# A change to a kernel

A Trainium2 kernel in raw Bass. Each change is traced through the code before it is run; then its result is given, and at the end why.

## The inputs

From the reference program:

~~~python
kernel_name = 'mk_perceiver_d1_seqx_r2_f82b91'
~~~

The reference program's inputs, by name, type and shape:

~~~text
x: float32 [16, 64, 512]
ctx_1024: float32 [16, 1601, 512]
mask_1x1xSxS2_if1: int32 [1, 1, 64, 1601]
L0_xattn_w_q: float32 [512, 512]
L0_xattn_b_q: float32 [512]
L0_xattn_w_k: float32 [512, 512]
L0_xattn_b_k: float32 [512]
L0_xattn_w_v: float32 [512, 512]
L0_xattn_b_v: float32 [512]
L0_xattn_w_o: float32 [512, 512]
L0_xattn_b_o: float32 [512]
L0_attn_wq: float32 [512, 512]
L0_attn_bq: float32 [512]
L0_attn_wk: float32 [512, 512]
L0_attn_bk: float32 [512]
L0_attn_wv: float32 [512, 512]
L0_attn_bv: float32 [512]
L0_attn_wo: float32 [512, 512]
L0_attn_bo: float32 [512]
L0_attn_rot_cos: float32 [2048, 16]
L0_attn_rot_sin: float32 [2048, 16]
L0_ffn_w_gate: float32 [2048, 512]
L0_ffn_w_up: float32 [2048, 512]
L0_ffn_w_down: float32 [512, 2048]
~~~

## The kernel

This version passes the check below. Parts that the changes do not touch are left out, as marked.

~~~python
from contextlib import ExitStack
import numpy as np
import concourse.bass as bass
import concourse.mybir as mybir
P = 128
B, S, D = 16, 64, 512
H, DK = 16, 32
S2 = 1601
FF = 2048
NC = D // DK
FFN_W = FF * D // 128
KC = D // P
ROWS = B * S
RT = ROWS // P
GROUPS = [range(0, RT // 2), range(RT // 2, RT)]
TILE_AT = [2 * (p % 4) + p // 4 for p in range(RT)]
G = D // P
PAIRS = H // 2
CH = -(-S2 // P)
S2P = S2 + S2 % 2
SB = 4
SW = -(-S2P // (2 * SB)) * 2
# ... lines 23 to 27 left out
TILE_OFF = [P * sum(TILE_CHUNKS[:j]) for j in range(TILES)]
TILE_COLS = [min(S2P, TILE_OFF[j] + P * TILE_CHUNKS[j]) - TILE_OFF[j] for j in range(TILES)]
# ... lines 30 to 50 left out
BANK = 512
# ... lines 52 to 55 left out
QSCALE = float(DK) ** -0.5
# ... lines 57 to 66 left out
class Ring:
    def __init__(self, banks, engines):
        self.banks, self.engines = banks, engines
    def bank(self, n):
# ... lines 71 to 73 left out
def build(nc, x, ctx, mask, xw_q, xb_q, xw_k, xb_k, xw_v, xb_v, xw_o, xb_o,
          aw_q, ab_q, aw_k, ab_k, aw_v, ab_v, aw_o, ab_o, rot_c, rot_s,
          w_gate, w_up, w_down, out):
    with ExitStack() as whole:
        def sem(name):
            return whole.enter_context(nc.semaphore(name))
        PS = whole.enter_context(nc.psum_tensor("PS", [P, 8, BANK], F32))
# ... lines 81 to 83 left out
        class Area:
            def __init__(self, start, end=size):
                self.at, self.end = start, end
            def put(self, name, shape, dt=F32):
                n = int(np.prod(shape[1:])) * (2 if dt == BF16 else 4)
                t = nc.alloc_sbuf_tensor_at(name, shape, dt, offset=base + self.at)
                self.at += -(-n // 32) * 32
                assert self.at <= self.end, (name, self.at, self.end)
                return t
# ... lines 93 to 95 left out
        featT = fixed.put("featT", [P, KC, ROWS])
# ... lines 97 to 124 left out
        pre = Area(turns_at, after_turns)
        x_n_at = pre.at
        x_n = pre.put("x_n", [P, RT, D])
        x_lo = Area(x_n_at).put("x_lo", [P, RT, KC, P], F32R)
        w_raw_at = [pre.at, pre.at + 4 * KC * D]
        w_raw = [pre.put(f"w_raw{i}", [P, KC, D]) for i in range(2)]
        wq_lo, wq_hi = (Area(at).put(n, [P, KC, D], F32R) for n, at in zip(("wq_lo", "wq_hi"), w_raw_at))
        rest = Area(after_turns)
        x_hi = rest.put("x_hi", [P, RT, KC, P], F32R)
        stat, mv = rest.put("stat", [P, RT, 6]), rest.put("mv", [P, RT, 2])
        rt_ = [rest.put(f"rt{i}", [P, RT]) for i in range(5)]
        two = Area(fixed.at, after_tiles)
        aw_at = two.at
        aw = {n: two.put("aw_" + n, [P, KC, D]) for n in ("xo", "v", "q", "k")}
        bias_at = two.at
        bias_rep = {n: two.put("bias_" + n, [P, D]) for n in ("xo", "v", "o")}
        bq_c, bk_c, bq_s = (two.put(n, [P, NC]) for n in ("bq_c", "bk_c", "bq_s"))
        rc, rs, qgain = (two.put(n, [P, 1]) for n in ("rc", "rs", "qgain"))
        rsq = two.put("rsq", [P, 2])
        st2, mv2 = two.put("st2", [P, RT, 6]), two.put("mv2", [P, RT, 2])
        r2 = [two.put(f"r2_{i}", [P, RT]) for i in range(5)]
        wpart = two.put("wpart", [P, 3, 4])
        wsum, wtot, wmean, wscale = (two.put(n, [P, 3]) for n in ("wsum", "wtot", "wmean", "wscale"))
        ident_b = two.put("ident_b", [P, P], BF16)
        late = Area(two.at)
        aw_out = Area(aw_at).put("aw_out", [P, KC, D])
        v2_at = late.at
        v2 = late.put("v2", [P, 2, B // 2, H // 2, DK + 1])
        vst_at = late.at
        vst = [late.put(f"vst{i}", [P, D]) for i in range(2)]
        h_sb_at = late.at
        h_sb = late.put("h_sb", [P, RT, D])
        q2_at = late.at
        q2 = late.put("q2", [P, ROWS // 4, NC])
        k2_at = late.at
        k2 = late.put("k2", [P, ROWS // 4, NC])
        raw_at = late.at
# ... lines 162 to 177 stand in the diff
            there = Area(v2_at + u * 4 * (B // 2) * (H // 2) * (DK + 1), vst_at)
            oT.append(there.put(f"oT{u}", [P, KC, ROWS // 2]))
            there = Area(k2_at + u * 2 * ROWS // 4 * NC, k2_at + (u + 1) * 2 * ROWS // 4 * NC)
            hqT.append(there.put(f"hqT{u}", [P, KC, ROWS // 2], BF16))
            hq += [there.put(f"hq{p}", [P, D], BF16) for p in GROUPS[u]]
        ffn = Area(raw_at, raw_at + 4 * FFN_W)
        gated = [ffn.put(f"gated{i}", [P, FF]) for i in range(2)]
        gq = [ffn.put(f"gq{i}", [P, FF], BF16) for i in range(2)]
        gqT = [ffn.put(f"gqT{i}", [P, FF // P, P], BF16) for i in range(2)]
# ... lines 187 to 219 left out
        OB = 3
# ... lines 221 to 248 left out
        def split_products(pe, psum, pairs, ready=None):
            n = len(pairs)
            for i, (lh, ll, rh, rl) in enumerate(pairs):
# ... lines 252 to 255 left out
                last = pe.matmul(psum, ll, rh, start=False, stop=(i == n - 1))
            return last
        def pe_fill(pe, b, s, n, first=False, part_ready=None):
# ... lines 259 to 265 left out
            bank = bank_of(s, n)
            if kind == "k":
                g = HG * (1 - s) + i
                gs = slice(g * P, (g + 1) * P)
                mm = split_products(pe, PS[:, bank, 0:TILE_COLS[j]], [
                    (wk_hi[:, k, gs], wk_lo[:, k, gs], c_hi[j][:, k, :], c_lo[j][:, k, :]) for k in range(KC)], part_ready)
            else:
                m = chunk_rows(i)
                cs = slice((i - TILE_C0[j]) * P, (i - TILE_C0[j]) * P + m)
                mm = split_products(pe, PS[0:m, bank, :], [
                    (c_hi[j][:, k, cs], c_lo[j][:, k, cs], wv_hi[:, k, :], wv_lo[:, k, :]) for k in range(KC)])
            mm.then_inc(filled, 1)
        def pe_phase(pe, b, s, fills, rows=None):
# ... lines 279 to 285 left out
            def scores(n):
# ... lines 287 to 296 left out
                for i in range(4):
                    for h in range(HG):
                        rows = slice(DK * i, DK * i + DK)
                        mm = pe.matmul(PS[S * h:S * h + S, i, 0:SW], q_now[rows, s, h, :],
                                       kT[rows, HG * s + h, n * SW:(n + 1) * SW], start=True, stop=True)
                mm.then_inc(qk_done, 1)
            def turn(i):
# ... lines 304 to 309 left out
                for part in range(2):
                    for c in PARTS[part]:
                        for h in range(HG):
                            rows = slice(S * h, S * h + S)
                            at = (c - PARTS[part][0]) * S
                            mm = pe.transpose(PS[:, 2 * part + h, at:at + S], prob[i][rows, c * P:(c + 1) * P],
# ... lines 316 to 318 left out
            def weigh(h):
# ... lines 320 to 328 left out
                for c in range(CH):
                    m = chunk_rows(c)
                    for i in range(4):
                        mm = pe.matmul(PS[DK * i:DK * i + DK, OB, S * h:S * h + S],
# ... lines 333 to 377 left out
        def empty_fill(eng_name, eng, b, s, n, first=False):
# ... lines 379 to 383 left out
            if kind == "k":
# ... lines 385 to 387 left out
                dst, src = kT[:, g, TILE_OFF[j]:TILE_OFF[j] + TILE_COLS[j]], src[:, 0:TILE_COLS[j]]
                if eng_name == "act":
                    ins = eng.activation(dst, src, ACT.Identity, bias=bk_col[:, g:g + 1])
# ... lines 391 to 398 left out
        def split(eng_name, eng, b, j, first=False):
# ... lines 400 to 563 left out
        def empty_pre(name, eng, f):
# ... lines 565 to 569 left out
            if f[0] == "x":
                t = f[1]
                eng.wait_ge(x_hi_ready, t + 1)
                ins = eng.tensor_tensor(x_lo[:, t, :, :], src.rearrange("p (k c) -> p k c", k=KC),
                                        x_hi[:, t, :, :].bitcast(F32), ALU.subtract)
            else:
                _, g, h = f
                dst = featT[:, g, h * BANK:(h + 1) * BANK]
                if name == "act":
                    eng.wait_ge(bias_ready, 1)
                    ins = eng.activation(dst, src, ACT.Identity, scale=-QSCALE, bias=bq_neg[:, g:g + 1])
                else:
                    ins = eng.tensor_scalar(dst, src, bq_col[:, g:g + 1], -QSCALE, ALU.add, ALU.mult)
# ... lines 583 to 591 left out
        def layernorm_scale(dve, tiles, stat, mv, r, step, sqrt_sem):
            before, group = tiles[0], tiles[0] // len(tiles)
# ... lines 594 to 597 left out
            for t in tiles:
                ins = dve.bn_aggr(mv[:, t, :], stat[:, t, :])
            ins.then_inc(step, 1)
            dve.wait_ge(step, n + 1)
            dve.tensor_scalar(r[0][:, ts], mv[:, ts, 1], EPS, None, ALU.add).then_inc(step, 1)
            dve.wait_ge(sqrt_sem, group + 1)
            dve.reciprocal(r[2][:, ts], r[1][:, ts]).then_inc(step, 1)
            dve.wait_ge(step, n + 3)
            dve.tensor_tensor(r[3][:, ts], r[0][:, ts], r[2][:, ts], ALU.mult).then_inc(step, 1)
            dve.wait_ge(step, n + 4)
            dve.tensor_tensor(r[2][:, ts], r[1][:, ts], r[3][:, ts], ALU.add).then_inc(step, 1)
            dve.wait_ge(step, n + 5)
            dve.tensor_scalar(r[3][:, ts], r[2][:, ts], 0.5, None, ALU.mult).then_inc(step, 1)
# ... lines 611 to 613 left out
        def layernorm_sqrt(act, tiles, r, step, sqrt_sem):
            before, group = tiles[0], tiles[0] // len(tiles)
            ts = slice(before, before + len(tiles))
            act.wait_ge(step, before + group * LN_STEPS + len(tiles) + 2)
            act.activation(r[1][:, ts], r[0][:, ts], ACT.Sqrt).then_inc(sqrt_sem, 1)
# ... lines 619 to 624 stand in the diff
        ln2_step, ln2_sqrt, h_ready = sem("ln2_step"), sem("ln2_sqrt"), sem("h_ready")
        ln3_step, ln3_sqrt, h3_ready = sem("ln3_step"), sem("ln3_sqrt"), sem("h3_ready")
        gain_step = sem("gain_step")
        v_stored = [sem(f"v_stored{i}") for i in range(2)]
        terns_of = (tern_gate, tern_up, tern_down)
# ... lines 630 to 634 left out
        raw_loaded = [sem(f"raw_loaded_{n}") for n in ("gate", "up", "down")]
        wpart_ready, wsum_ready, wtot_ready, wmean_step = (
            sem(n) for n in ("wpart_ready", "wsum_ready", "wtot_ready", "wmean_step"))
        w_scaled, w_taken, tern_ready = sem("w_scaled"), sem("w_taken"), sem("tern_ready")
        ident_b_ready = sem("ident_b_ready")
        quant_step, rounded, quantised = (sem(n) for n in ("quant_step", "rounded", "quantised"))
        gquant_step, grounded, gquantised = (sem(n) for n in ("gquant_step", "grounded", "gquantised"))
        stored = sem("stored")
        SMALL_LOADS = [(bias_rep["xo"], xb_o), (bias_rep["v"], ab_v), (bias_rep["o"], ab_o), (bq_c, ab_q),
                       (bk_c, ab_k), (rc, rot_c), (rs, rot_s)]
# ... lines 645 to 657 stand in the diff
        for t in range(RT + 1):
            parts = [[(w, (t, n), e) for w, e in (("gate", "act"), ("up", "dve"))] if t < RT else []
                     for n in range(FF // BANK)]
            TAIL += parts[0] + parts[1] + parts[2]
            if t >= 1:
                TAIL += [("g", (t - 1, n), "act") for n in range(2)]
            TAIL += parts[3]
            if t >= 1:
                TAIL.append(("down", t - 1, "dve"))
            if t == 3:
                TAIL += [("x", p, "act") for p in GROUPS[1]]
        TAIL_ENGINES = [f[2] for f in TAIL]
        TAIL_BANKS = [4 + n % 4 if n < SHARED else 6 + n % 2 if n < ALONE else (n - ALONE) % 8
                      for n in range(len(TAIL))]
        at2 = {f[:2]: n for n, f in enumerate(TAIL)}
        KV_READ = fill_count(B - 1, 0, NF[0] - 1)
        VALUES_READ = fill_count(B - 1, 0, max(n for n in range(NF[0]) if FILLS[0][n][0] == "v"))
        STEPS = 2 * PAIRS
        OCT = H // 2
        def emptied2_by(n):
            e = TAIL_ENGINES[n]
            return emptied2[e], sum(x == e for x in TAIL_ENGINES[:n + 1])
# ... lines 680 to 687 left out
        def fill2(pe, kind, i, half=None):
            n = at2[(kind, i)]
            bank = PS[:, TAIL_BANKS[n], :]
            if half != 1:
                same = [m for m in range(n) if TAIL_BANKS[m] == TAIL_BANKS[n]]
                if same:
                    pe.wait_ge(*emptied2_by(same[-1]))
                elif TAIL_BANKS[n] >= FB0:
                    pe.wait_ge(*emptied_at(B - 1, max(o for o in range(NF[0]) if FB0 + ALL_BANKS[o] == TAIL_BANKS[n])))
            part = range(KC) if half is None else range(2 * half, 2 * half + 2)
            def chunks4(lhs, rhs):
                for k in part:
                    mm = pe.matmul(bank, lhs(k), rhs(k), start=(k == 0), stop=(k == KC - 1))
                return mm
            if kind == "y":
                if i == 0:
                    pe.wait_ge(aw_loaded["xo"], 16)
                if i == RT - 1:
                    pe.wait_ge(o_taken, B * G + 1)
                mm = chunks4(lambda k: featT[:, k, rows_of(i)], lambda k: aw["xo"][:, k, :])
            elif kind == "h":
                pe.wait_ge(h_ready, i + 1)
                for k in range(KC):
                    mm = pe.transpose(bank[:, k * P:(k + 1) * P], h_sb[:, i, k * P:(k + 1) * P], ident[:, :])
# ... lines 712 to 731 stand in the diff
                    pe.wait_ge(o2_taken, STEPS // 2 * (i // 4 + 1))
                for k in range(KC):
                    mm = pe.transpose(bank[:, k * P:(k + 1) * P], o_sb[:, i, k * P:(k + 1) * P], ident[:, :])
            elif kind == "z":
                if i == 0:
                    pe.wait_ge(aw_loaded["o"], 16)
                if i in (GROUPS[0][0], GROUPS[1][0]) and half != 1:
                    pe.wait_ge(*emptied2_by(at2[("o", i + len(GROUPS[0]) - 1)]))
                mm = chunks4(lambda k: oT[i // 4][:, k, half_rows(i)], lambda k: aw_out[:, k, :])
            elif kind == "x":
# ... lines 742 to 744 left out
                for k in range(KC):
                    mm = pe.transpose(bank.bitcast(BF16)[:, k * P:(k + 1) * P], hq[i][:, k * P:(k + 1) * P],
                                      ident_b[:, :])
            elif kind in ("gate", "up"):
# ... lines 749 to 752 left out
                if t in (GROUPS[0][0], GROUPS[1][0]) and m == 0:
                    pe.wait_ge(*emptied2_by(at2[("x", t + len(GROUPS[0]) - 1)]))
                mm = chunks4(lambda k: hqT[t // 4][:, k, half_rows(t)],
                             lambda k: w[:, k * FF + m * BANK:k * FF + (m + 1) * BANK])
            elif kind == "g":
                t, m = i
                pe.wait_ge(gquantised, t + 1)
                for c in range(8):
                    mm = pe.transpose(bank.bitcast(BF16)[:, c * P:(c + 1) * P],
                                      gq[t % 2][:, (8 * m + c) * P:(8 * m + c + 1) * P], ident_b[:, :])
            else:
                if i == 0:
                    pe.wait_ge(tern_ready, 12)
                pe.wait_ge(*emptied2_by(at2[("g", (i, 1))]))
                for c in range(FF // P):
                    mm = pe.matmul(bank, gqT[i % 2][:, c, :], tern_down[:, c * D:(c + 1) * D],
                                   start=(c == 0), stop=(c == FF // P - 1))
            if half != 0:
                mm.then_inc(filled2, 1)
        def pe_tail(pe):
# ... lines 773 to 781 stand in the diff
                        for i in range(2):
                            at = ((2 * u + i) * H + OCT * octet + hh) * 4
                            mm = pe.matmul(PS[S * i:S * i + S, j - j0, hh * S:hh * S + S],
                                           q2[DK * j:DK * j + DK, at:at + 4, :].rearrange("p r c -> p (r c)"),
                                           k2[DK * j:DK * j + DK, at:at + 4, :].rearrange("p r c -> p (r c)"),
                                           start=True, stop=True)
                mm.then_inc(s2_done, 1)
            def self_turn(st):
# ... lines 790 to 793 left out
                for q in range(4):
                    mm = pe.transpose(PS[:, 2 + st % 2, q * P:(q + 1) * P], src[:, q * P:(q + 1) * P], ident[:, :])
                mm.then_inc(turned2, 1)
            def self_weigh(st):
                u, octet, j = place(st)
                pe.wait_ge(pT2_ready, st + 1)
                if st == 0:
                    pe.wait_ge(v2_ones, 1)
                    for n in range(SHARED - 4, SHARED):
                        if TAIL_BANKS[n] in (4, 5):
                            pe.wait_ge(*emptied2_by(n))
                else:
                    pe.wait_ge(o2_taken, st)
                if st in (0, STEPS // 2):
                    pe.wait_ge(v2_loaded[u], 16 * RT)
                for q in range(4):
                    for par in range(2):
                        for i in range(2):
                            keys = slice(S * par, S * par + S)
                            mm = pe.matmul(PS[S * i:S * i + S, 4 + par, q * (DK + 1):(q + 1) * (DK + 1)],
                                           pT2[st % 2][keys, q, S * i:S * i + S],
                                           v2[keys, u, 2 * j + i, 4 * octet + q, :], start=True, stop=True)
                mm.then_inc(pv2_done, 1)
            def attend(u, fills):
                first, last = STEPS // 2 * u, STEPS // 2 * (u + 1) - 1
                self_scores(first // 2)
                fill2(pe, *fills[0], 0)
                for st in range(first, last + 1):
                    if st % 2 and st < last:
                        self_scores(st // 2 + 1)
# ... lines 824 to 847 stand in the diff
                fill2(pe, kind, i)
        def act_empty(act, kind, i):
            n = at2[(kind, i)]
            src = PS[:, TAIL_BANKS[n], :]
            act.wait_ge(filled2, n + 1)
# ... lines 853 to 864 stand in the diff
                    act.wait_ge(pv2_done, STEPS // 2)
                ins = act.activation(oT[i // 4][:, :, half_rows(i)], src.rearrange("p (k c) -> p k c", k=KC), ACT.Copy)
            elif kind == "x":
                ins = act.activation(hqT[i // 4][:, :, half_rows(i)],
                                     src.bitcast(BF16)[:, 0:D].rearrange("p (k c) -> p k c", k=KC), ACT.Copy)
            elif kind == "gate":
                t, m = i
                if t >= 2:
                    act.wait_ge(gquantised, t - 1)
                ins = act.activation(gated[t % 2][:, m * BANK:(m + 1) * BANK], src, ACT.Silu,
                                     scale=dq_gate[:, t:t + 1])
            else:
                t, m = i
                ins = act.activation(gqT[t % 2][:, 8 * m:8 * m + 8, :].rearrange("p c r -> p (c r)"),
                                     src.bitcast(BF16), ACT.Copy)
            ins.then_inc(emptied2["act"], 1)
# ... lines 881 to 889 stand in the diff
                first, last = STEPS // 2 * u, STEPS // 2 * (u + 1) - 1
                for st in range(first, last + 2):
                    if st <= last:
                        act.wait_ge(shifted2, st + 1)
                        act.activation(p2[st % 2][:, :, :], p2[st % 2][:, :, :], ACT.Exp).then_inc(exp2_done, 1)
                    if st > first:
                        t = st - 1
                        act.wait_ge(turned2, t + 1)
                        if t >= 2:
# ... lines 899 to 907 stand in the diff
            layernorm_sqrt(act, GROUPS[1], r2, ln2_step, ln2_sqrt)
            for q in range(4):
# ... lines 910 to 927 stand in the diff
                act_empty(act, "o", p)
            layernorm_sqrt(act, GROUPS[0], r2, ln3_step, ln3_sqrt)
            for p in GROUPS[0]:
                act_empty(act, "x", p)
            layernorm_sqrt(act, GROUPS[1], r2, ln3_step, ln3_sqrt)
            for n in range(at2[("gate", (0, 0))], len(TAIL)):
                if TAIL_ENGINES[n] == "act":
                    act_empty(act, *TAIL[n][:2])
        def pool_tail(pool):
            pool.wait_ge(aw_loaded["small"], SMALLS * 16)
            for t in range(RT):
                pool.wait_ge(x_again[t // 4], 16)
                pool.tensor_tensor(x_res[:, t, :], x_res[:, t, :], bias_rep["xo"][:, :], ALU.add).then_inc(xo_added, 1)
# ... lines 941 to 956 stand in the diff
        def dve_empty(dve, kind, i):
            n = at2[(kind, i)]
            src = PS[:, TAIL_BANKS[n], :]
            if kind == "y":
                dve.wait_ge(xo_added, i + 1)
            if kind == "v" and i >= 2:
                dve.wait_ge(v_stored[i % 2], 16 * (i // 2))
            if kind == "z":
                dve.wait_ge(o_added, i + 1)
            dve.wait_ge(filled2, n + 1)
# ... lines 967 to 976 stand in the diff
        def dve_tail(dve):
            def total_weights(i):
# ... lines 979 to 988 stand in the diff
                dve.wait_ge(w_scaled, 4 * i + q + 1)
                dve.tensor_scalar(terns_of[i][:, part], raw[:, part], -MAGIC, 1.0, ALU.add, ALU.min).then_inc(w_taken, 1)
                dve.wait_ge(w_taken, 4 * i + q + 1)
                dve.tensor_scalar(terns_of[i][:, part], terns_of[i][:, part], -1.0, None,
                                  ALU.max).then_inc(tern_ready, 1)
            def added_rows(first):
                return lambda p: dve.wait_ge(*emptied2_by(at2[(first, p)]))
            def normalise2(tiles):
                layernorm_scale(dve, tiles, st2, mv2, r2, ln2_step, ln2_sqrt)
                for p in tiles:
                    dve.tensor_scalar(h_sb[:, p, :], x_res[:, p, :], mv2[:, p, 0:1], r2[4][:, p:p + 1],
                                      ALU.subtract, ALU.mult).then_inc(h_ready, 1)
            normalise2(GROUPS[0])
            dve_empty(dve, "y", RT - 2)
            dve_empty(dve, "y", RT - 1)
            layernorm_moments(dve, GROUPS[1], added_rows("y"), x_res, st2, ln2_step)
            normalise2(GROUPS[1])
            dve.tensor_tensor(rsq[:, 0:1], rc[:, :], rc[:, :], ALU.mult).then_inc(gain_step, 1)
            dve.tensor_tensor(rsq[:, 1:2], rs[:, :], rs[:, :], ALU.mult).then_inc(gain_step, 1)
            dve.wait_ge(gain_step, 2)
# ... lines 1009 to 1025 stand in the diff
                sums = PS[:, 4:6, 0:4 * (DK + 1)].rearrange("p a (q d) -> p a q d", d=DK + 1)
                rl = rl2[:, st % 2, :].rearrange("p (a q) -> p a q", a=2)
                dve.reciprocal(rl, sums[:, :, :, DK]).then_inc(rl2_ready, 1)
                dve.wait_ge(rl2_ready, st + 1)
                o = o_sb[:, 4 * u + j, OCT * DK * octet:OCT * DK * (octet + 1)].rearrange(
                    "p (q a d) -> p a q d", a=2, d=DK)
                dve.tensor_tensor(o, sums[:, :, :, 0:DK], rl.unsqueeze(3).to_broadcast([P, 2, 4, DK]),
                                  ALU.mult).then_inc(o2_taken, 1)
            def attend(u):
                first, last = STEPS // 2 * u, STEPS // 2 * (u + 1) - 1
                for st in range(first, last + 1):
                    bank = PS[:, st % 2, :].rearrange("p (a k) -> p a k", k=S)
                    dve.wait_ge(s2_done, st // 2 + 1)
                    dve.tensor_reduce(m2[:, st % 2, :], bank, AX.X, ALU.max).then_inc(max2_ready, 1)
                    dve.wait_ge(max2_ready, st + 1)
                    if st >= 2:
                        dve.wait_ge(turned2, st - 1)
                    dve.tensor_tensor(p2[st % 2][:, :, :], bank, m2[:, st % 2, :].unsqueeze(2).to_broadcast([P, 8, S]),
# ... lines 1044 to 1065 stand in the diff
                dve.wait_ge(h3_ready, before + len(tiles))
                dve.tensor_reduce(am[:, ts], h3[:, ts, :], AX.X, ALU.max,
                                  apply_absolute_value=True).then_inc(quant_step, 1)
                dve.wait_ge(quant_step, base + 1)
# ... lines 1070 to 1072 left out
                dve.tensor_scalar(dq[:, ts], am[:, ts], 1.0 / 127.0, None, ALU.mult).then_inc(quant_step, 1)
                dve.wait_ge(quant_step, base + 4)
                dve.tensor_scalar(qs[:, ts], qs[:, ts], 127.0, None, ALU.mult).then_inc(quant_step, 1)
                dve.tensor_scalar(dq_gate[:, ts], dq[:, ts], wmean[:, 0:1], None, ALU.mult).then_inc(quant_step, 1)
                dve.tensor_scalar(dq_up[:, ts], dq[:, ts], wmean[:, 1:2], None, ALU.mult).then_inc(quant_step, 1)
                dve.wait_ge(quant_step, base + 7)
            def normalise3(tiles):
                for p in tiles:
                    dve.tensor_scalar(h3[:, p, :], x_res[:, p, :], mv2[:, p, 0:1], r2[4][:, p:p + 1],
                                      ALU.subtract, ALU.mult).then_inc(h3_ready, 1)
            def quantise(tiles):
                for p in tiles:
                    row = h3[:, p, :]
                    dve.tensor_scalar(row, row, qs[:, p:p + 1], MAGIC, ALU.mult, ALU.add).then_inc(rounded, 1)
                    dve.wait_ge(rounded, p + 1)
                    dve.tensor_scalar(hq[p][:, :], row, -MAGIC, 127.0, ALU.add, ALU.min).then_inc(quantised, 1)
            layernorm_moments(dve, GROUPS[0], added_rows("z"), x_res, st2, ln3_step)
            layernorm_scale(dve, GROUPS[0], st2, mv2, r2, ln3_step, ln3_sqrt)
            normalise3(GROUPS[0])
            row_scales(GROUPS[0])
# ... lines 1093 to 1100 stand in the diff
                kind, t, e = TAIL[n]
                if e != "dve":
                    continue
                src = PS[:, TAIL_BANKS[n], :]
                if kind == "down":
                    dve.wait_ge(filled2, n + 1)
                    dve.scalar_tensor_tensor(out=x_res[:, t, :], in0=src, scalar=dq2[:, t:t + 1],
                                             in1=x_res[:, t, :], op0=ALU.mult, op1=ALU.add).then_inc(emptied2["dve"], 1)
# ... lines 1109 to 1111 left out
                dve.wait_ge(*emptied2_by(at2[("gate", (t, i))]))
                dve.wait_ge(filled2, n + 1)
                dve.scalar_tensor_tensor(out=g, in0=src, scalar=dq_up[:, t:t + 1], in1=g, op0=ALU.mult,
                                         op1=ALU.mult).then_inc(emptied2["dve"], 1)
                if i == FF // BANK - 1:
                    row = gated[t % 2][:, :]
                    dve.wait_ge(*emptied2_by(n))
# ... lines 1119 to 1125 left out
                    dve.tensor_scalar(dq2[:, t:t + 1], am2[:, t:t + 1], wmean[:, 2:3], 1.0 / 127.0, ALU.mult,
                                      ALU.mult).then_inc(gquant_step, 1)
# ... lines 1128 to 1141 left out
        def sync_tail(sp):
            sp.wait_ge(filled, VALUES_READ)
            for name, src in (("xo", xw_o), ("v", aw_v)):
                sp.dma_start(aw[name][:, :, :], src).then_inc(aw_loaded[name], 16)
            sp.wait_ge(filled, KV_READ)
            for dst, src in SMALL_LOADS:
                sp.dma_start(dst[:, :], src).then_inc(aw_loaded["small"], 16)
            x_rows = x.rearrange("(j u p) d -> u p j d", u=2, p=P)
            for u in range(2):
                sp.dma_start(x_res[:, 4 * u:4 * u + 4, :], x_rows[u]).then_inc(x_again[u], 16)
            for name, src in (("q", aw_q), ("k", aw_k)):
                sp.dma_start(aw[name][:, :, :], src).then_inc(aw_loaded[name], 16)
            sp.wait_ge(o_taken, B * G + 1)
            sp.dma_start(raw[:, :], w_gate).then_inc(raw_loaded[0], 16)
            sp.wait_ge(filled2, at2[("y", RT - 1)] + 1)
            sp.dma_start(aw_out[:, :, :], aw_o).then_inc(aw_loaded["o"], 16)
            v_rows = v_scratch.rearrange("(t p) d -> t p d", p=P)
            v_keys = v_scratch.rearrange("r d -> (r d)").rearrange("(j u iq par t d) -> u par t j iq d",
                                                                   j=4, u=2, par=2, t=S, d=DK)
            def load_values(p):
                u, j = p // 4, p % 4
                sp.wait_ge(v_stored[p % 2], 16 * (p // 2 + 1))
                for par in range(2):
                    sp.dma_start(v2[S * par:S * par + S, u, 2 * j:2 * j + 2, :, 0:DK].rearrange("p i q d -> p (i q) d"),
                                 v_keys[u, par, :, j]).then_inc(v2_loaded[u], 16)
            for p in range(RT):
                sp.wait_ge(*emptied2_by(at2[("v", p)]))
                sp.dma_start(v_rows[TILE_AT[p]], vst[p % 2][:, :]).then_inc(v_stored[p % 2], 16)
                if p:
                    load_values(p - 1)
            load_values(RT - 1)
            for i in (1, 2):
                sp.wait_ge(w_taken, 4 * i)
                sp.dma_start(raw[:, :], RAW_WEIGHTS[i]).then_inc(raw_loaded[i], 16)
            out_rows = out.rearrange("(t p) d -> t p d", p=P)
            for t in range(RT):
                sp.wait_ge(*emptied2_by(at2[("down", t)]))
                sp.dma_start(out_rows[TILE_AT[t]], x_res[:, t, :]).then_inc(stored, 16)
            sp.wait_ge(stored, 16 * RT)
        block = whole.enter_context(nc.Block())
        @block.sync
        def _(sp):
            sp.dma_start(w_raw[0][:, 0:2, :], xw_k[:, 0:2, :]).then_inc(w_first, 16)
            cols = slice(TILE_OFF[2], TILE_OFF[2] + TILE_COLS[2])
            sp.dma_start(c_raw[2][:, 0:2, :], ctx[0, :, 0:2, cols]).then_inc(c_first, 16)
            sp.dma_start(w_raw[0][:, 2:4, :], xw_k[:, 2:4, :]).then_inc(w_loaded[0], 16)
            sp.dma_start(c_raw[2][:, 2:4, :], ctx[0, :, 2:4, cols]).then_inc(c_loaded[2], 16)
            for dst, src in ((bk_col, xb_k), (bv_col, xb_v), (bq_col, xb_q)):
                sp.dma_start(dst[:, :], src).then_inc(small_loaded, 16)
            load_tile(sp, 0, 0)
            load_tile(sp, 0, 1)
            sp.dma_start(w_raw[1][:, :, :], xw_v).then_inc(w_loaded[1], 16)
            load_tile(sp, 0, 3)
            sp.dma_start(x_n[:, :, :], x.rearrange("(t p) d -> p t d", p=P)).then_inc(x_loaded, 16)
            sp.wait_ge(w_lo_ready, 2)
            sp.wait_ge(w_hi_ready, 2)
            sp.dma_start(w_raw[0][:, :, :], xw_q).then_inc(w_loaded[0], 16)
            for half in range(2):
                sp.dma_start(nmask[64 * half:64 * half + 64, 0:S2].bitcast(I32), mask).then_inc(mask_loaded, 16)
            for b in range(B - 1):
                for j in TILE_ORDER:
                    sp.wait_ge(filled, fill_count(b, 0, TILE_LAST[j]))
# ... lines 1204 to 1206 left out
        def _(pool):
# ... lines 1208 to 1215 left out
            for i in range(4):
                ins = pool.memset(prob[i][:, S2W:CH * P], 0.0)
# ... lines 1218 to 1220 left out
        def _(act):
# ... lines 1222 to 1266 left out
        def _(dve):
# ... lines 1268 to 1334 left out
        def _(pe):
# ... lines 1336 to 1343 left out
            def turn_rows():
                for t in range(RT):
                    bank = pre_bank(pre_at[("x", t, 0)])
                    pe.wait_ge(x_normed, t + 1)
                    for k in range(KC):
                        mm = pe.transpose(PS[:, bank, k * P:(k + 1) * P], x_n[:, t, k * P:(k + 1) * P], ident[:, :])
                    mm.then_inc(pre_filled, 1)
            def queries(g):
                for h in range(2):
                    bank = pre_bank(pre_at[("q", g, h)])
# ... lines 1354 to 1360 left out
                    mm = split_products(pe, PS[:, bank, :].rearrange("p (t c) -> p t c", c=P), [
# ... lines 1362 to 1426 left out
~~~

## The check

Each version is built for the chip and then run in the instruction-level simulator with its race detector on. The run must end, and the outputs must be finite and agree with the reference within bounds. A version can fail by a data race, a semaphore race, a deadlock, NaN or inf, wrong values, a read of memory that it has not written, or a refusal by the build. The simulator fills memory that was never written with NaN and refuses most reads of bytes that still belong to an earlier tile.

## Change 1, to the kernel above

~~~diff
--- before.py
+++ after.py
@@ -162,16 +162,17 @@
         raw = late.put("raw", [P, FFN_W])
         tern_gate = late.put("tern_gate", [P, FFN_W], BF16)
         o_sb = late.put("o_sb", [P, RT, D])
+        m2, rl2 = (late.put(n, [P, 2, 8]) for n in ("m2", "rl2"))
+        ones = late.put("ones", [P, P])
         p2 = [Area(bias_at + i * 4 * D).put(f"p2_{i}", [P, 8, S]) for i in range(2)]
         over_v = Area(aw_at + 4 * KC * D, aw_at + 4 * KC * D * 2)
-        pT2 = [over_v.put(f"pT2_{i}", [P, 4, P]) for i in range(2)]
-        m2, rl2 = (over_v.put(n, [P, 2, 8]) for n in ("m2", "rl2"))
+        last_quarter = Area(aw_at + 4 * KC * D * 4 - 2 * FF, aw_at + 4 * KC * D * 4)
+        pT2 = [last_quarter.put(f"pT2_{i}", [P, 4, P]) for i in range(2)]
         am, qs, dq, dq_gate, dq_up, am2, qs2, dq2 = (
             over_v.put(n, [P, RT]) for n in ("am", "qs", "dq", "dq_gate", "dq_up", "am2", "qs2", "dq2"))
         terns = Area(aw_at + 4 * KC * D * 2, aw_at + 4 * KC * D * 4)
         tern_up = Area(h_sb_at, q2_at).put("tern_up", [P, FFN_W], BF16)
         tern_down = terns.put("tern_down", [P, FFN_W], BF16)
-        abs_down = Area(vst_at, h_sb_at).put("abs_down", [P, FF], BF16)
         h3 = Area(q2_at, k2_at).put("h3", [P, RT, D])
         oT, hqT, hq = [], [], []
         for u in range(2):
@@ -619,6 +620,7 @@
         aw_loaded = {n: sem("aw_loaded_" + n) for n in ("xo", "v", "q", "k", "o", "small")}
         xo_added = sem("xo_added")
         x_again = [sem(f"x_again{u}") for u in range(2)]
+        ones_there = sem("ones_there")
         o_added = sem("o_added")
         filled2 = sem("filled2")
         emptied2 = {"act": sem("emptied2_act"), "dve": sem("emptied2_dve")}
@@ -645,13 +647,15 @@
         SMALLS = len(SMALL_LOADS)
         v_scratch = nc.dram_tensor("v_scratch", [ROWS, D], F32).ap()
         RAW_WEIGHTS = (w_gate, w_up, w_down)
-        TAIL = [("y", p, "dve") for p in range(RT)]
-        for group in GROUPS:
-            TAIL += [("h", p, "act") for p in group] + [("v", p, "dve") for p in group]
-        TAIL += [("q", (0, n), "act") for n in range(4)] + [("k", (0, n), "dve") for n in range(4)]
+        TAIL = [("y", p, "dve") for p in range(RT)] + [("h", p, "act") for p in GROUPS[0]]
+        TAIL += [("v", p, "dve") for p in range(3)] + [("h", p, "act") for p in GROUPS[1]] + [("v", 3, "dve")]
+        TAIL += [("q", n, "act") for n in range(NC // 2)]
+        TAIL += [("k", n, "dve") for n in range(NC // 2)]
+        TAIL.insert(len(TAIL) - NC // 2 - 6, ("w", 0, "dve"))
+        TAIL.insert(len(TAIL) - 2, ("w", 1, "dve"))
         SHARED = len(TAIL)
-        TAIL += [("q", (1, n), "act") for n in range(4)] + [("k", (1, n), "dve") for n in range(4)]
-        TAIL += [("o", p, "act") for p in GROUPS[0]] + [("z", p, "dve") for p in GROUPS[0]]
+        TAIL += [("v", p, "dve") for p in GROUPS[1]]
+        TAIL += [("o", p, "act") for p in GROUPS[0]] + [("w", 2, "dve")] + [("z", p, "dve") for p in GROUPS[0]]
         ALONE = len(TAIL)
         TAIL += [("o", p, "act") for p in GROUPS[1]] + [("z", p, "dve") for p in GROUPS[1]]
         TAIL += [("x", p, "act") for p in GROUPS[0]]
@@ -712,20 +716,24 @@
             elif kind == "v":
                 if i == 0:
                     pe.wait_ge(aw_loaded["v"], 16)
-                if i in (GROUPS[0][0], GROUPS[1][0]):
+                if i in (GROUPS[0][0], GROUPS[1][0]) and half != 1:
                     pe.wait_ge(*emptied2_by(at2[("h", i + len(GROUPS[0]) - 1)]))
                 mm = chunks4(lambda k: featT[:, k, rows_of(i)], lambda k: aw["v"][:, k, :])
+            elif kind == "w":
+                pe.wait_ge(wsum_ready, i + 1)
+                pe.wait_ge(ones_there, 1)
+                mm = pe.matmul(bank[:, 0:1], ones[:, :], wsum[:, i:i + 1], start=True, stop=True)
             elif kind in ("q", "k"):
-                u, m = i
-                if i == (0, 0):
+                if i == 0:
                     pe.wait_ge(aw_loaded[kind], 16)
-                for cc in (range(4) if half is None else part):
-                    c = 4 * m + cc
+                    pe.wait_ge(*emptied2_by(at2[("h", RT - 1)]))
+                for cc in range(2):
+                    c = 2 * i + cc
                     for k in range(KC):
                         for j in range(4):
-                            mm = pe.matmul(bank[32 * j:32 * j + 32, cc * P:(cc + 1) * P],
+                            mm = pe.matmul(bank[32 * j:32 * j + 32, cc * 256:cc * 256 + 256],
                                            aw[kind][:, k, DK * c:DK * c + DK],
-                                           featT[:, k, (2 * j + u) * P:(2 * j + u + 1) * P],
+                                           featT[:, k, j * 256:(j + 1) * 256],
                                            start=(k == 0), stop=(k == KC - 1))
             elif kind == "o":
                 if i in (GROUPS[0][0], GROUPS[1][0]):
@@ -773,9 +781,9 @@
             def self_scores(m):
                 if m:
                     pe.wait_ge(shifted2, 2 * m)
-                if m in (0, STEPS // 4):
-                    pe.wait_ge(*emptied2_by(at2[("k", (4 * m // STEPS, 3))]))
-                    pe.wait_ge(*emptied2_by(at2[("q", (4 * m // STEPS, 3))]))
+                else:
+                    pe.wait_ge(*emptied2_by(at2[("k", NC // 2 - 1)]))
+                    pe.wait_ge(*emptied2_by(at2[("q", NC // 2 - 1)]))
                 u, octet, j0 = place(2 * m)
                 for hh in range(OCT):
                     for j in (j0, j0 + 1):
@@ -824,24 +832,18 @@
                     self_turn(st)
                     if st > first:
                         self_weigh(st - 1)
-                    if st < last:
-                        h = st - first + 1
+                    if st != last - 1:
+                        h = min(st - first + 1, 7)
                         fill2(pe, *fills[h // 2], h % 2)
-            fill2(pe, "y", RT - 1)
-            for group in GROUPS:
-                for kind in ("h", "v"):
-                    for p in group:
-                        fill2(pe, kind, p)
-            for kind in ("q", "k"):
-                for m in range(4):
-                    fill2(pe, kind, (0, m))
-            attend(0, [("q", (1, m)) for m in range(4)])
-            fill2(pe, "k", (1, 0))
+            for kind, i, _ in TAIL[RT - 1:SHARED]:
+                fill2(pe, kind, i)
+            attend(0, [("v", p) for p in GROUPS[1]])
             self_weigh(STEPS // 2 - 1)
-            for m in range(1, 4):
-                fill2(pe, "k", (1, m))
-            for p in GROUPS[0]:
-                fill2(pe, "o", p)
+            fill2(pe, "o", 0)
+            fill2(pe, "o", 1)
+            fill2(pe, "o", 2)
+            fill2(pe, "o", 3)
+            fill2(pe, "w", 2)
             attend(1, [("z", p) for p in GROUPS[0]])
             self_weigh(STEPS - 1)
             for kind, i, _ in TAIL[ALONE:]:
@@ -853,12 +855,11 @@
             if kind == "h":
                 ins = act.activation(featT[:, :, rows_of(i)], src.rearrange("p (k c) -> p k c", k=KC), ACT.Copy)
             elif kind == "q":
-                u, m = i
-                if i == (0, 0):
+                if i == 0:
                     act.wait_ge(gain_step, 4)
-                for cc in range(4):
-                    c = 4 * m + cc
-                    ins = act.activation(q2[:, u * P:(u + 1) * P, c], src[:, cc * P:(cc + 1) * P], ACT.Identity,
+                for cc in range(2):
+                    c = 2 * i + cc
+                    ins = act.activation(q2[:, :, c], src[:, cc * 256:cc * 256 + 256], ACT.Identity,
                                          scale=qgain[:, 0:1], bias=bq_s[:, c:c + 1])
             elif kind == "o":
                 if i == 0:
@@ -881,9 +882,9 @@
         def act_tail(act):
             def sum_weights(i, q):
                 act.wait_ge(raw_loaded[i], 16)
-                dst = abs_down[:, :] if i == 2 else terns_of[i][:, q * FF:(q + 1) * FF]
-                if i == 2:
-                    act.wait_ge(wpart_ready, 4 * i + q)
+                dst = terns_of[i][:, q % 3 * FF:(q % 3 + 1) * FF]
+                if q == 3:
+                    act.wait_ge(wpart_ready, 4 * i + 1)
                 act.activation(dst, raw[:, q * FF:(q + 1) * FF], ACT.Abs,
                                accum_out=wpart[:, i, q:q + 1]).then_inc(wpart_ready, 1)
             def attend(u):
@@ -899,9 +900,6 @@
                             act.wait_ge(pv2_done, t - 1)
                         act.activation(pT2[t % 2][:, :, :].rearrange("p q c -> p (q c)"), PS[:, 2 + t % 2, :],
                                        ACT.Copy).then_inc(pT2_ready, 1)
-                    if u == 0 and (st - first) % 2:
-                        m = (st - first) // 2
-                        act_empty(act, "q", (1, m))
             layernorm_sqrt(act, GROUPS[0], r2, ln2_step, ln2_sqrt)
             for p in GROUPS[0]:
                 act_empty(act, "h", p)
@@ -910,18 +908,14 @@
                 sum_weights(0, q)
             for p in GROUPS[1]:
                 act_empty(act, "h", p)
-            for m in range(4):
-                act_empty(act, "q", (0, m))
+            for m in range(NC // 2):
+                act_empty(act, "q", m)
             for q in range(4):
                 sum_weights(1, q)
             attend(0)
-            act.wait_ge(v_stored[0], 16 * RT // 2)
-            act.wait_ge(v_stored[1], 16 * RT // 2)
-            for q in range(2):
-                sum_weights(2, q)
             for p in GROUPS[0]:
                 act_empty(act, "o", p)
-            for q in range(2, 4):
+            for q in range(4):
                 sum_weights(2, q)
             attend(1)
             for p in GROUPS[1]:
@@ -941,16 +935,14 @@
             pool.wait_ge(o_taken, B * G + 1)
             pool.memset(v2[:, :, :, :, DK:DK + 1], 1.0).then_inc(v2_ones, 1)
             pool.tensor_copy(ident_b[:, :], ident[:, :]).then_inc(ident_b_ready, 1)
+            pool.memset(ones[:, :], 1.0).then_inc(ones_there, 1)
             for i in range(3):
                 if i == 1:
                     for t in range(RT):
                         pool.wait_ge(h_ready, t + 1)
                         pool.tensor_tensor(x_res[:, t, :], x_res[:, t, :], bias_rep["o"][:, :],
                                            ALU.add).then_inc(o_added, 1)
-                pool.wait_ge(wsum_ready, i + 1)
-                pool.partition_all_reduce(wtot[:, i:i + 1], wsum[:, i:i + 1], P,
-                                          bass.bass_isa.ReduceOp.add).then_inc(wtot_ready, 1)
-                pool.wait_ge(wmean_step, 2 * i + 2)
+                pool.wait_ge(wmean_step, i + 1)
                 for q in range(4):
                     part = raw[:, q * FF:(q + 1) * FF]
                     pool.tensor_scalar(part, part, wscale[:, i:i + 1], MAGIC, ALU.mult, ALU.add).then_inc(w_scaled, 1)
@@ -967,10 +959,11 @@
             if kind == "v":
                 ins = dve.tensor_tensor(vst[i % 2][:, :], src, bias_rep["v"][:, :], ALU.add)
             elif kind == "k":
-                u, m = i
-                ins = dve.tensor_tensor(k2[:, u * P:(u + 1) * P, 4 * m:4 * m + 4].rearrange("p r c -> p c r"),
-                                        src.rearrange("p (c r) -> p c r", c=4),
-                                        bk_c[:, 4 * m:4 * m + 4].unsqueeze(2).to_broadcast([P, 4, P]), ALU.add)
+                for cc in range(2):
+                    c = 2 * i + cc
+                    ins = dve.tensor_scalar(k2[:, :, c], src[:, cc * 256:cc * 256 + 256], bk_c[:, c:c + 1], None, ALU.add)
+            elif kind == "w":
+                ins = dve.tensor_scalar(wmean[:, i:i + 1], src[:, 0:1], 1.0 / (FF * D), 1e-5, ALU.mult, ALU.max)
             else:
                 ins = dve.tensor_tensor(x_res[:, i, :], src, x_res[:, i, :], ALU.add)
             ins.then_inc(emptied2["dve"], 1)
@@ -979,10 +972,8 @@
                 dve.wait_ge(wpart_ready, 4 * i + 4)
                 dve.tensor_reduce(wsum[:, i:i + 1], wpart[:, i, :], AX.X, ALU.add).then_inc(wsum_ready, 1)
             def mean_weight(i):
-                dve.wait_ge(wtot_ready, i + 1)
-                dve.tensor_scalar(wmean[:, i:i + 1], wtot[:, i:i + 1], 1.0 / (FF * D), 1e-5, ALU.mult,
-                                  ALU.max).then_inc(wmean_step, 1)
-                dve.wait_ge(wmean_step, 2 * i + 1)
+                dve_empty(dve, "w", i)
+                dve.wait_ge(*emptied2_by(at2[("w", i)]))
                 dve.reciprocal(wscale[:, i:i + 1], wmean[:, i:i + 1]).then_inc(wmean_step, 1)
             def ternary(i, q):
                 part = slice(q * FF, (q + 1) * FF)
@@ -1009,17 +1000,19 @@
             dve.tensor_scalar(qgain[:, :], rsq[:, 0:1], rsq[:, 1:2], QSCALE, ALU.add, ALU.mult).then_inc(gain_step, 1)
             dve.wait_ge(gain_step, 3)
             dve.tensor_scalar(bq_s[:, :], bq_c[:, :], qgain[:, 0:1], None, ALU.mult).then_inc(gain_step, 1)
-            for p in range(4):
+            for p in GROUPS[0]:
                 dve_empty(dve, "v", p)
             total_weights(0)
             mean_weight(0)
-            for p in range(4, RT):
-                dve_empty(dve, "v", p)
-                ternary(0, p - 4)
-            for m in range(4):
-                dve_empty(dve, "k", (0, m))
-            total_weights(1)
+            for q in range(4):
+                ternary(0, q)
+            for m in range(6):
+                if m == 5:
+                    total_weights(1)
+                dve_empty(dve, "k", m)
             mean_weight(1)
+            for m in range(6, NC // 2):
+                dve_empty(dve, "k", m)
             def take_output2(st):
                 u, octet, j = place(st)
                 dve.wait_ge(pv2_done, st + 1)
@@ -1044,22 +1037,24 @@
                                       ALU.subtract).then_inc(shifted2, 1)
                     if st - first >= 2:
                         take_output2(st - 2)
-                    if u == 0 and st % 2 and st >= 1:
-                        ternary(1, st // 2)
-                    if u == 1 and (st - first) in (3, 5, 7):
-                        dve_empty(dve, "z", (st - first) // 2 - 1)
+                    if st - first in (3, 5, 7):
+                        m = (st - first) // 2 - 1
+                        dve_empty(dve, "z" if u else "v", m if u else 4 + m)
+                        if u:
+                            ternary(2, m)
+                    if u == 0 and st in (2, 3, 4, 5):
+                        ternary(1, st - 2)
             attend(0)
             take_output2(STEPS // 2 - 2)
-            dve_empty(dve, "k", (1, 0))
+            dve_empty(dve, "v", RT - 1)
             take_output2(STEPS // 2 - 1)
-            for m in range(1, 4):
-                dve_empty(dve, "k", (1, m))
             total_weights(2)
             mean_weight(2)
             attend(1)
             take_output2(STEPS - 2)
             dve_empty(dve, "z", 3)
             take_output2(STEPS - 1)
+            ternary(2, 3)
             def row_scales(tiles):
                 before, group = tiles[0], tiles[0] // len(tiles)
                 ts, base = slice(before, before + len(tiles)), 7 * group
@@ -1093,8 +1088,6 @@
             quantise(GROUPS[0])
             for p in GROUPS[1]:
                 dve_empty(dve, "z", p)
-            for q in range(4):
-                ternary(2, q)
             layernorm_moments(dve, GROUPS[1], added_rows("z"), x_res, st2, ln3_step)
             layernorm_scale(dve, GROUPS[1], st2, mv2, r2, ln3_step, ln3_sqrt)
             for n in range(at2[("gate", (0, 0))], len(TAIL)):
~~~

### Trace

**Step 1. The diff, hunk by hunk.**
- Buffers: `m2`, `rl2` move to `late`, and `ones` is added there. `pT2` moves to the last 2*FF = 4096 bytes of the `aw` block. `abs_down` goes.
- A semaphore `ones_there` is added.
- `TAIL`: q and k become 8 fills each with an integer index, three `("w", i, "dve")` fills appear, and v 4..7 move after `SHARED`.
- `fill2`: a `w` matmul by `ones`; q/k use 256-column blocks; the v wait gains `half != 1`.
- `self_scores`: one wait on the last k and q, at m = 0.
- `attend` on PE: fill schedule changed; `pe_tail` follows `TAIL[RT - 1:SHARED]`, with v 4..7 as the fills of `attend(0)`.
- `act_empty`, `act_tail`: q by halves of a bank; `sum_weights` writes into `terns_of[i]`, and (2, q) moves after the o fills.
- Pool: memset of `ones`; `partition_all_reduce` removed; the wait on `wmean_step` becomes i + 1.
- DVE: new k and w emptying, new `mean_weight`, v 4..6 emptied inside `attend(0)` and v7 after it, ternary calls moved.
- `sync_tail` is not in the diff.

**Step 2. Layout of `pT2`.** Each `aw` tensor is 4*4*512 = 8192 bytes, so `aw` spans 32768 bytes in the order xo, v, q, k. `pT2` is 2 × 2048 bytes and fills the last 4096 bytes exactly, inside `aw["k"]`. `tern_down` covers bytes 16384 to 32768, so its quarter 3 is `pT2`. Does a weight pass write there early? `sum_weights(2, q)` uses `q % 3`, quarters 0, 1, 2, 0. `ternary(2, 3)` is issued after `take_output2(STEPS - 1)`, which waits `pv2_done`, so the last read of `pT2` is over. This placement holds.

**Step 3. Numbering of `TAIL`.** Entries: y 0..7, h 8..11, v0..2 at 12..14, h4..7 at 15..18, v3 at 19, then 8 q and 8 k, making 36. The first insert is at 36 − 8 − 6 = 22, so w0 follows q0 and q1. The length is then 37 and the second insert is at 35, so w1 stands just before k6. `SHARED` = 38; v4..v7 are 38..41, o0..3 are 42..45, w2 is 46, z0..3 are 47..50. PE issues in that order. DVE empties y, v0..3, w0, k0..5, w1, k6, k7, v4..7, w2, z: also that order. The counts of `filled2` and `emptied2` agree.

**Step 4. The w fill.** `ones` is [P, P] and `wsum[:, i:i + 1]` is [P, 1]; `bank[:, 0:1]` receives the total on every partition. Pool writes `ones` before its loop and increments `ones_there`; PE waits for it. DVE reads one PSUM column, which is legal. w0 waits `wsum_ready` 1; DVE reaches `total_weights(0)` after v3, which is entry 19, before w0. ACT runs `sum_weights(0, q)` before h4..7, from `raw_loaded[0]`, which `sync_tail` issues before its v loop. w0 can proceed.

**Step 5. The second sum. Can w1 be met?** PE at entry 35 does `pe.wait_ge(wsum_ready, i + 1)` with i = 1. DVE gives this in `total_weights(1)`, called when m == 5, before k5 is emptied:
`dve.wait_ge(wpart_ready, 4 * i + 4)`, that is 8. ACT gives the second four counts in `sum_weights(1, q)`, after all eight q fills, and begins with `act.wait_ge(raw_loaded[i], 16)`, i = 1.

Who raises `raw_loaded[1]`? In `sync_tail`:
`for i in (1, 2): sp.wait_ge(w_taken, 4 * i)` then `sp.dma_start(raw[:, :], RAW_WEIGHTS[i])`. `w_taken` 4 comes from `ternary(0, 0..3)`, already done on DVE before k0. That wait is met.

But this loop stands after `for p in range(RT): sp.wait_ge(*emptied2_by(at2[("v", p)]))`. The sync stream executes its waits in order, so the w_up load is issued only after v4, v5, v6 and v7 have been emptied.

**Step 6. Following that wait with numbers.** For v4 (entry 38), `emptied2_by` asks for the DVE count: 8 y + 4 v + w0 + 8 k + w1 + v4 = 23. When DVE enters `total_weights(1)` it has emptied 8 + 4 + 1 + 5 = 18. The next five would be k5, w1, k6, k7 and v4, all behind that call in DVE's stream. On PE, v4's fill is in `attend(0)`, behind w1's wait.

The circle is therefore:
- SP waits for v4's emptying, 23, before loading w_up.
- ACT waits for w_up in `sum_weights(1, 0)`.
- DVE waits for `wpart_ready` 8, standing at 4.
- PE waits for `wsum_ready` 2 at w1, before v4 is filled.

Could another printed line load `raw` with w_up? The only printed increments of `raw_loaded[1]` are in this loop. In the old order all eight v fills came before any second weight sum, so SP could pass the v loop; moving v4..7 behind w1 closes the circle.

**Step 7. Faults beyond the stall.** `p2` is unchanged: `Area(bias_at + i * 4 * D)`, so `p2[1]` is the 2048 bytes of `bias_rep["v"]`. DVE now empties v4 at st = 3 with `src, bias_rep["v"]`, after `p2[1]` was written at st = 1 and 3. ACT's in-place `Exp` for st = 3 waits `shifted2` 4, and nothing orders it with that read. This is a data race and gives wrong biases too, but the code lies behind the stall of step 6.

**Step 8. Places before the stall.** q and k wait for h7's emptying and read featT columns j*256 to (j+1)*256, complete by then. `sum_weights(i, 3)` rewrites quarter 0 and waits `wpart_ready` 4i + 1, so the two writes are ordered. Growth in `late` is 128 + 512 bytes; the total rests on lines left out.

**Step 9. Weighing.** The circle SP, ACT, DVE, PE holds on every schedule, and it is met before `attend(0)`, where the race over `bias_rep["v"]` would show. The forecast is a deadlock, with all four streams waiting around the second weight sum.

Verdict before the run: it deadlocks (chance of passing: 3 in 100).

### Result

The version deadlocked.

~~~text
DeadlockException: Deadlock detected!
simulate(): machine quiescent with 31 timeline(s) still parked — deadlock:
  core 0 I-21756: parked on SemWait { wait: SyncWait { sync_type: semaphore, id: 181, ant_name: Some("wsum_ready"), wait_mode: sem_ge_imm, wait_value: Some(2), wait_reg: None }, receive_overhead_ns: 12 }
  core 0 I-2503: parked on SemWait { wait: SyncWait { sync_type: semaphore, id: 178, ant_name: Some("raw_loaded_up"), wait_mode: sem_ge_imm, wait_value: Some(16), wait_reg: None }, receive_overhead_ns: 8 }
  core 0 I-355: parked on SemWait { wait: SyncWait { sync_type: semaphore, id: 155, ant_name: Some("emptied2_dve"), wait_mode: sem_ge_imm, wait_value: Some(23), wait_reg: None }, receive_overhead_ns: 0 }
  core 0 I-456: parked on SemWait { wait: SyncWait { sync_type: semaphore, id: 183, ant_name: Some("wmean_step"), wait_mode: sem_ge_imm, wait_value: Some(2), wait_reg: None }, receive_overhead_ns: 35 }
[cut]
~~~

## Trying a fix

Step 6's circle: `wsum_ready` 2 is PE at w1, `raw_loaded_up` 16 is ACT, `emptied2_dve` 23 is SP at v4. The w_up load must precede that wait, and so must `load_values(3)`, which `self_weigh(0)` needs. Step 7's `p2[1]` moves to Pool's finished `bias_rep["o"]`.

~~~diff
--- before.py
+++ after.py
@@ -165,5 +165,5 @@
         m2, rl2 = (late.put(n, [P, 2, 8]) for n in ("m2", "rl2"))
         ones = late.put("ones", [P, P])
-        p2 = [Area(bias_at + i * 4 * D).put(f"p2_{i}", [P, 8, S]) for i in range(2)]
+        p2 = [Area(bias_at + i * 8 * D).put(f"p2_{i}", [P, 8, S]) for i in range(2)]
         over_v = Area(aw_at + 4 * KC * D, aw_at + 4 * KC * D * 2)
         last_quarter = Area(aw_at + 4 * KC * D * 4 - 2 * FF, aw_at + 4 * KC * D * 4)
@@ -1032,4 +1032,6 @@
                     dve.tensor_reduce(m2[:, st % 2, :], bank, AX.X, ALU.max).then_inc(max2_ready, 1)
                     dve.wait_ge(max2_ready, st + 1)
+                    if st == 1:
+                        dve.wait_ge(o_added, RT)
                     if st >= 2:
                         dve.wait_ge(turned2, st - 1)
@@ -1159,12 +1161,15 @@
                                  v_keys[u, par, :, j]).then_inc(v2_loaded[u], 16)
             for p in range(RT):
+                if p == RT // 2:
+                    load_values(p - 1)
+                    sp.wait_ge(w_taken, 4)
+                    sp.dma_start(raw[:, :], RAW_WEIGHTS[1]).then_inc(raw_loaded[1], 16)
                 sp.wait_ge(*emptied2_by(at2[("v", p)]))
                 sp.dma_start(v_rows[TILE_AT[p]], vst[p % 2][:, :]).then_inc(v_stored[p % 2], 16)
-                if p:
+                if p and p != RT // 2:
                     load_values(p - 1)
             load_values(RT - 1)
-            for i in (1, 2):
-                sp.wait_ge(w_taken, 4 * i)
-                sp.dma_start(raw[:, :], RAW_WEIGHTS[i]).then_inc(raw_loaded[i], 16)
+            sp.wait_ge(w_taken, 8)
+            sp.dma_start(raw[:, :], RAW_WEIGHTS[2]).then_inc(raw_loaded[2], 16)
             out_rows = out.rearrange("(t p) d -> t p d", p=P)
             for t in range(RT):
~~~

SP needs only v0 to v3 and `w_taken` 4 before w_up, all ahead of `total_weights(1)`. `v2_loaded[0]` reaches 128 before `self_weigh(0)` needs it. `o_added` 8 depends only on `wmean_step` 1 and `h_ready` 8, so the new wait cannot close a circle, and it frees `bias_rep["o"]` for `p2[1]`. The remaining risk is a reader or an overlap in left-out lines, or a further fault in the code never reached so far. Chance of passing: 84 in 100.

The patched version passed the check.

The run confirms that the stall is gone and that the moved `p2[1]` leaves no race the check reports; a chip did not run it. The patch cures both, but the `p2[1]` hunk and its `o_added` wait were not tested alone. The forecast's "depends only on" is false: Pool's stream also waits for `aw_loaded["small"]`, `x_again` and `o_taken`, all met earlier. Its "SP needs only" is false too: before w_up, SP also waits for the stores of v0 to v3 through `v_stored`, and for `filled`, `o_taken` and `filled2` at the head of `sync_tail`. None of these needs the w_up load or v4.

## Why change 1 failed

The rule is in the code: a wait whose increments lie behind itself, in its own stream or in streams that wait for it, is never met. Before the change, DVE emptied all eight v fills ahead of `total_weights(1)`, and that order protected SP's loop. A chip would hang as well, since the Trainium skill's page on debugging hangs names unsatisfiable semaphore waits as a cause.

The trace in hindsight. The forecast of a deadlock was right. Steps 5 and 6 decided it. The result settles the waits of SP, ACT and PE; DVE's place in `total_weights(1)` rests on the code.

Step 7's second fault, `p2[1]` over `bias_rep["v"]` while v4 to v7 still read it, was never run, since the stall comes first. The patched version does not have it, so its pass does not show what the check would have said of it. Step 8's space total rested on left-out lines; the failing version was built and ran as far as the deadlock, so the growth in `late` was not refused.

The trace did not reach one more circle: with only the w_up load moved, `load_values(3)` would still stand behind the wait for v4. `self_weigh(0)` needs those loads, and DVE empties v4 only after `take_output2(1)`. The patched version moves both.

To carry over. When a change moves fills behind a step that needs a later load, walk the loading queue's own stream in order and check that no wait ahead of that load, or ahead of any other load in the stream, asks for one of the moved fills too early. Also check whether buffers laid over an operand are written before the moved reads.
